# A change to a kernel

A Trainium2 kernel in raw Bass. Each change is traced through the code before it is run; then its result is given, and at the end why.

## The inputs

From the reference program:

~~~python
kernel_name = 'mk_sandwich_d1_jaxref_r8_5de0bf'
~~~

The reference program's inputs, by name, type and shape:

~~~text
L0_attn_x: float32 [4, 1024, 128]
L0_attn_ln_g: float32 [128]
L0_attn_ln_b: float32 [128]
L0_attn_wq: float32 [128, 1024]
L0_attn_bq: float32 [1024]
L0_attn_wk: float32 [128, 1024]
L0_attn_bk: float32 [1024]
L0_attn_wv: float32 [128, 1024]
L0_attn_bv: float32 [1024]
L0_attn_w0: float32 [1024, 128]
L0_attn_b0: float32 [128]
L0_ffn_router_w: float32 [8, 128]
L0_ffn_lora_down: float32 [8, 16, 128]
L0_ffn_lora_up: float32 [8, 128, 16]
~~~

## The kernel

This version passes the check below. Parts that the changes do not touch are left out, as marked.

~~~python
import concourse.bass as bass
from concourse import mybir
from contextlib import ExitStack
def sandwich_kernel(nc, x, ln_gb, w_pairs, qk_bias, bv, w0, b0, router_t, down_t, up_r, out, sums_dram):
    fp32, fp32r, bf16 = mybir.dt.float32, mybir.dt.float32r, mybir.dt.bfloat16
    ALU = mybir.AluOpType
    ACT = mybir.ActivationFunctionType
    AX = mybir.AxisListType
    P = 128
    T, E = x.shape
    B = 4
    S = T // B
    QB = S // P
    HD = w0.shape[0]
    D = 64
    PAIRS = HD // P
    N = B * PAIRS
    HALF = S // 2
    EXPERTS = router_t.shape[1]
    RANK = P // EXPERTS
    EPS = 1e-5
    SCALE = D ** -0.5
    MASKED = -1e30
    TILES = [[(0, 7, 512, 0)], [(0, 6, 512, 0)], [(0, 5, 512, 0)],
             [(0, 1, 256, 0)], [(0, 4, 512, 0)], [(0, 3, 512, 0)], [(0, 2, 384, 0), (0, 0, 128, 384)],
             [(1, 7, 512, 0)], [(1, 6, 384, 0), (1, 4, 128, 384)], [(1, 5, 256, 0)]]
    STEPS = len(TILES)
    T_STEPS = [range(0, 3), range(3, 7), range(7, 10)]
    BLOCKS = [[(0, 512, 512, 0, False)], [(0, 0, 512, 0, True)], [(1, 512, 512, 0, False)],
              [(1, 128, 384, 0, True), (3, 384, 128, 384, True)], [(2, 512, 512, 0, False)], [(3, 512, 512, 0, False)],
              [(2, 256, 256, 0, True), (6, 768, 256, 256, True)],
              [(4, 512, 512, 0, True)], [(5, 640, 384, 0, True), (7, 896, 128, 384, True)]]
    BLOCK_STEPS = len(BLOCKS)
    S_STEPS = [(1, range(3, 6)), (1, range(6, 9)), (2, range(0, 3))]
    ORDER = ["STSTTS", "STTSTTS", "STSTTS"]
    RING = 5
# ... lines 37 to 43 stand in the diff
        found = []
        c, i = divmod(t, PAIRS) if t >= 0 else (0, -1)
        after, before = 1 <= c < B and t < N, 0 <= c < B - 1 and t >= 0
        x, y = ((1, 0), (1, 0), (0, 1))[g]
        if t == -2:
            x = (1, 0, 1)[g]
        if t + 2 < N:
            found.append(((("q", t + 2, 0), ("k", t + 2, 0), ("v", (t + 2) // 2, t % 2))[g], x))
        if g == 0:
            if 2 <= t < N:
                found.append((("out", t - 2, 0), y))
            if 1 <= t < N:
                found.insert(0, (("sum", t - 1, 0), "sc"))
            if t == 0:
                found.insert(0, (("c0", 0, 0), "sc"))
        if g == 2 and -1 <= t < N - 1:
            found.insert(0, (("m", t + 1, 0), "sc"))
# ... lines 61 to 71 left out
    USE = {}
    count = {"sc": 0, 0: 0, 1: 0}
    filled = {}
# ... lines 75 to 80 left out
    filled[N, 0] = dict(count)
# ... lines 82 to 95 left out
    with ctx:
# ... lines 97 to 100 left out
        def sem(name):
            return ctx.enter_context(nc.semaphore(name))
# ... lines 103 to 107 left out
        ones = sb("ones", [P, D])
# ... lines 109 to 111 left out
        router_sb = sb("router_sb", [P, EXPERTS])
        down_sb = sb("down_sb", [P, P])
        up_sb = sb("up_sb", [P, E])
        up_gated = sb("up_gated", [P, E])
        both_ways = sb("both_ways", [P, E])
        minus_half = sb("minus_half", [P, QB])
        earlier = sb("earlier", [P, EXPERTS, EXPERTS])
        own = sb("own", [P, EXPERTS])
        bias_col = sb("bias_col", [P, PAIRS, 2])
        w0_sb = sb("w0_sb", [P, PAIRS, E])
        wqk_high, wqk_low = (sb(f"wqk_{i}", [P, PAIRS, 2, P], fp32r) for i in ("high", "low"))
        wv_high, wv_low = (sb(f"wv_{i}", [P, PAIRS, P], fp32r) for i in ("high", "low"))
        x_high, x_low = (sb(f"x_{i}", [P, S], fp32r) for i in ("high", "low"))
# ... lines 125 to 128 left out
        total = sb("total", [P, 2, 2, 2, HALF])
# ... lines 130 to 137 left out
        inv_sums = sb("inv_sums", [P, 4, 4])
        inv_row = sb("inv_row", [P, S])
        o_raw = [sb(f"o_raw{i}", [P, S]) for i in range(2)]
        o_norm = sb("o_norm", [P, S])
        acc = [sb(f"acc{i}", [P, QB, E]) for i in range(2)]
        gate = sb("gate", [P, 8, EXPERTS])
        rank8 = sb("rank8", [P, 2, EXPERTS, EXPERTS])
        first_tok = sb("first_tok", [P, P])
        x_a = sb("x_a", [P, QB, E])
        y_a = sb("y_a", [P, QB, E])
        z_a = x_a
        x_b = sb("x_b", [P, QB, E])
        res_b = sb("res_b", [P, QB, E])
        u_b = sb("u_b", [P, QB, E])
        u_t = sb("u_t", [P, S])
        stats = [sb(f"stats{i}", [P, QB, 6]) for i in range(5)]
        moments = [sb(f"moments{i}", [P, QB, 4]) for i in range(5)]
        sc = ps("sc", [P, 3, HALF])
        st = [ps(f"st{i}", [P, 2, HALF]) for i in range(2)]
        po = ps("po", [P, HALF])
        s_small, s_const, s_w_high, s_w_low = (sem(n) for n in ("s_small", "s_const", "s_w_high", "s_w_low"))
        s_w = [sem("s_w_first"), sem("s_w_rest")]
        s_x = [sem("s_x_first"), sem("s_x_second")]
        s_xa, s_xb, s_cols, s_zero = sem("s_xa"), sem("s_xb"), sem("s_cols"), sem("s_zero")
        s_link, s_pool_link, s_zt_out = sem("s_link"), sem("s_pool_link"), sem("s_zt_out")
        s_least = sem("s_least")
        s_var, s_root = sem("s_var"), sem("s_root")
        s_ya0 = sem("s_ya0")
        s_ya, s_y, s_z0, s_z, s_zt = sem("s_ya"), sem("s_y"), sem("s_z0"), sem("s_z"), sem("s_zt")
        s_xt, s_xhigh, s_xlow = sem("s_xt"), sem("s_xhigh"), sem("s_xlow")
        s_r, s_x1, s_u, s_ut_out, s_first = sem("s_r"), sem("s_x1"), sem("s_u"), sem("s_ut_out"), sem("s_first")
# ... lines 169 to 177 stand in the diff
        s_high = sem("s_high")
        s_score, s_max, s_shift, s_shift_row = (sem(n) for n in ("s_score", "s_max", "s_shift", "s_shift_row"))
# ... lines 180 to 185 stand in the diff
        def reach(eng, semaphore, count):
            if count > 0:
                eng.wait_ge(semaphore, count)
        def at(*use):
            bank, _ = USE[use]
            return sc[:, SPOT[use], :] if bank == "sc" else st[bank][:].rearrange("p h q -> p (h q)")
        def wait_filled(eng, *use):
            bank, index = USE[use]
            eng.wait_ge(s_fill[bank], index + 1)
        def wait_taken(eng, *use):
            bank, index = USE[use]
            eng.wait_ge(s_free[bank], index + 1)
        def root_count(norm, c):
            order = ROOTS
            for b in range(B):
                for _, _, n, ahead in ROOT_TIMES:
                    of = b + 1 if ahead else b - 1
                    if 0 <= of < B and (n > 1 or of > 0):
# ... lines 204 to 209 stand in the diff
            return ring[:, ring_count(n, s) % RING]
        def ring_count(n, s):
            return n * len(SUMMED) + SUMMED.index(s)
        SUMS = sum(len(TILES[s]) for s in SUMMED)
        def sums_before(s):
            return sum(len(TILES[k]) for k in SUMMED if k < s)
        def half_of(s):
            return TILES[s][0][0]
        @block.sync
        def _(sp):
            flat = sums_dram.rearrange("h p i -> (h p i)").rearrange("(g q) -> g q", g=4)
            def load_x(dst, c, done):
                sp.dma_start(dst[:], x[bass.ds(c * S, S), :].rearrange("(t p) e -> p t e", p=P)).then_inc(done, 16)
            def load_weights(first, count):
                sp.dma_start(wt[:, first:first + count, :],
                             w_pairs[first:first + count, :, :].rearrange("a p n -> p a n")).then_inc(s_w[first > 0], 16)
# ... lines 226 to 233 left out
            def gather_sums(n):
                wait_taken(sp, "sum", n, 0)
# ... lines 236 to 239 left out
            def spread_sums(n):
                sp.wait_ge(s_inv, n + 1)
                reach(sp, s_inv_row, 32 * n)
                sp.dma_start(flat.rearrange("g (p i) -> p g i", p=P), inv_sums[:]).then_inc(s_inv_out, 16)
                sp.wait_ge(s_inv_out, 16 * (n + 1))
# ... lines 245 to 249 left out
            for half in range(2):
                sp.dma_start(x_a[:, 4 * half:4 * half + 4, :],
                             x[bass.ds(half * HALF, HALF), :].rearrange("(t p) e -> p t e", p=P)).then_inc(s_x[half], 16)
            for dst, src in ((ln_col[:], ln_gb), (bias_col[:], qk_bias.rearrange("a p n -> p a n"))):
                sp.dma_start(dst, src).then_inc(s_cols, 16)
            load_weights(0, 2)
            load_weights(2, 6)
            for dst, src in ((router_sb[:], router_t), (both_ways[:], down_t), (up_sb[:], up_r),
                             (b0_row[:], b0.to_broadcast([P, E])),
                             (w0_sb[:], w0.rearrange("(a p) e -> p a e", p=P))):
                sp.dma_start(dst, src).then_inc(s_small, 16)
# ... lines 261 to 282 left out
            sp.wait_ge(s_res, B - 1)
            sp.dma_start(out[(B - 2) * S:(B - 1) * S, :].rearrange("(t p) e -> p t e", p=P), res_b[:]).then_inc(s_out, 16)
            for a in range(2):
                sp.wait_ge(s_last, a + 1)
                sp.dma_start(out[bass.ds((B - 1) * S + a * HALF, HALF), :].rearrange("(t p) e -> p t e", p=P),
                             y_a[:, 4 * a:4 * a + 4, :]).then_inc(s_out, 16)
            sp.wait_ge(s_out, 16 * (B + 1))
        @block.gpsimd
        def _(pool):
# ... lines 292 to 294 left out
            nc.gpsimd.memset(ones[:], 1.0).then_inc(s_const, 1)
# ... lines 296 to 310 left out
            def roots_of(norm, count, part=slice(0, QB)):
                mean, variance, root, moved = (moments[norm][:, part, a:a + 1].rearrange("p t o -> p (t o)") for a in range(4))
                pool.wait_ge(s_var, count)
                pool_link(nc.gpsimd.tensor_tensor(root, variance, minus_half[:, part], ALU.pow))
                nc.gpsimd.tensor_tensor(moved, mean, root, ALU.mult).then_inc(s_root, 1)
            def shifts(n):
# ... lines 317 to 320 left out
                nc.gpsimd.tensor_tensor(shift[:, :, 1, :], least[:, :, QB:], shift[:, :, 0, :], ALU.subtract).then_inc(s_shift, 1)
            def start_acc(c):
# ... lines 323 to 325 left out
                nc.gpsimd.tensor_tensor(acc[c % 2][:], y_a[:], b0_row[:].unsqueeze(1).to_broadcast([P, QB, E]),
                                        ALU.add).then_inc(s_y, 1)
            def add_res(c):
                pool.wait_ge(s_n3, c + 1)
                nc.gpsimd.tensor_tensor(res_b[:], res_b[:], x_b[:], ALU.add).then_inc(s_res, 1)
            def add(n, s):
                half = half_of(s)
                pool.wait_ge(s_exp, STEPS * n + s + 1)
                pool.wait_ge(s_pv, STEPS * n + FIRST[half] + 1)
                for k, (_, _, w, col) in enumerate(TILES[s]):
                    reach(pool, s_add, SUMS * n + sums_before(s) + k)
                    so_far = total[:, half, n % 2, :, 0:w]
                    nc.gpsimd.tensor_tensor(so_far, so_far, tile_of(n, s)[:, :, col:col + w], ALU.add).then_inc(s_add, 1)
            def normalise(n):
                pool.wait_ge(s_inv_row, 32 * (n + 1))
                pool.wait_ge(s_o, 2 * n + 2)
                if n:
                    wait_filled(pool, "out", n - 1, 0)
                nc.gpsimd.tensor_tensor(o_norm[:], o_raw[n % 2][:], inv_row[:], ALU.mult).then_inc(s_norm, 1)
# ... lines 345 to 350 left out
            def gate_constants():
# ... lines 352 to 355 left out
                nc.gpsimd.affine_select(out=own[:], in_=own[:], compare_op=ALU.is_ge, fill=0.0, base=RANK - 1,
                                        pattern=[[RANK, EXPERTS]], channel_multiplier=-1).then_inc(s_const, 1)
            def halves_of_masks():
                pool.wait_ge(s_const, 3)
                for h in range(2):
                    rows = slice(h * D, (h + 1) * D)
# ... lines 362 to 382 left out
            nc.gpsimd.tensor_copy(bv_wide, bv_col[:].unsqueeze(2).to_broadcast([P, PAIRS, P])).then_inc(s_bvw, 1)
            for t in SLOTS:
                c, i = divmod(t, PAIRS) if t >= 0 else (0, -1)
                after, before = 1 <= c < B and t < N, 0 <= c < B - 1 and t >= 0
                for g in range(3):
                    for slot, stretch, norm, ahead in ROOT_TIMES:
                        if (slot, stretch) == (i, g) and (before if ahead else after):
                            roots_of(norm, root_count(norm, c + 1 if ahead else c - 1))
# ... lines 391 to 394 left out
                    if (i, g) == (3, 1) and after:
                        pool.wait_ge(s_xb, 16 * c)
                        pool.wait_ge(s_r, c)
                        nc.gpsimd.tensor_tensor(x_b[:], x_b[:], res_b[:], ALU.add).then_inc(s_x1, 1)
                    if (i, g) == (5, 1) and before:
                        start_acc(c + 1)
                    for s in T_STEPS[g]:
                        if 0 <= t < N and s in SUMMED and (t, s) not in LAST_SUMS:
                            add(t, s)
                        if s == 4 and -1 <= t < N - 1:
# ... lines 405 to 416 stand in the diff
            made = {}
            def need(semaphore, count):
                if count > made.get(semaphore, 0):
                    made[semaphore] = count
                    pe.wait_ge(semaphore, count)
            def need_taken(*use):
                bank, index = USE[use]
                need(s_free[bank], index + 1)
            def next_use(use):
                bank, index = USE[use]
                need(s_free[bank], index)
                if bank == "sc":
# ... lines 429 to 435 left out
            def turn_four(src, a, bank):
                for j in range(4):
                    last = nc.tensor.transpose(bank[:, j * P:(j + 1) * P], src[:, 4 * a + j, :], ident[:])
                return last
            def project(weight, n):
# ... lines 441 to 445 left out
                high, low = wqk_high[:, p, weight, :], wqk_low[:, p, weight, :]
                for c in range(2):
                    if not b:
                        need(s_xlow, c + 1)
                    dst, tokens = at(*use)[:, c * HALF:(c + 1) * HALF], slice(c * HALF, (c + 1) * HALF)
# ... lines 451 to 454 left out
            def project_v(n, part):
# ... lines 456 to 461 left out
                high, low = (w[:, p:p + 2, :].rearrange("p a c -> p (a c)") for w in (wv_high, wv_low))
                for a in range(4):
                    t = 4 * part + a
                    dst, tokens = at("v", n, part)[:, a * 2 * P:(a + 1) * 2 * P], slice(t * P, (t + 1) * P)
# ... lines 466 to 469 left out
            def score(n, s):
# ... lines 471 to 477 left out
                rows = [slice(h * D, (h + 1) * D) for h in range(2)]
# ... lines 479 to 487 left out
            def score_t(n, s):
                half = half_of(s)
# ... lines 490 to 496 left out
                rows = [slice(h * D, (h + 1) * D) for h in range(2)]
# ... lines 498 to 519 left out
            def weigh(n, s):
                half = half_of(s)
                need(s_exp, STEPS * n + s + 1)
                if s in FIRST:
                    need(s_o, 2 * n + half)
                if s == 0:
                    need_taken("v", n // 2, 1)
                for k, (_, j, w, col) in enumerate(TILES[s]):
                    for h in range(2):
                        c0 = (n % 2) * P + h * D
                        last = nc.tensor.matmul(po[h * D:(h + 1) * D, 0:w], v_sb[(n // 2) % 2][:, j, c0:c0 + D],
                                                tile_of(n, s)[:, h, col:col + w], start=(s in FIRST),
                                                stop=(s in LAST and k + 1 == len(TILES[s])))
                last.then_inc(s_pv, 1)
            def sum_up(n):
                need(s_add, SUMS * (n + 1))
                for half in range(2):
                    for h in range(2):
                        g = 2 * half + h
                        last = nc.tensor.matmul(at("sum", n, 0)[32 * g:32 * g + 32, :], ones[:, 0:32], total[:, half, n % 2, h, :],
                                                start=True, stop=True)
# ... lines 541 to 558 stand in the diff
                                           ident_bf[:])
            def project_out(n):
                need(s_norm, n + 1)
                for t in range(QB):
                    last = nc.tensor.matmul(at("out", n, 0)[:, t * P:(t + 1) * P], o_norm[:, t * P:(t + 1) * P],
                                            w0_sb[:, n % PAIRS, :], start=True, stop=True)
                return last
            def project_up(a, bank):
                for j in range(4):
                    t = 4 * a + j
                    last = nc.tensor.matmul(bank[:, j * P:(j + 1) * P], u_t[:, t * P:(t + 1) * P], both_ways[:],
                                            start=True, stop=True)
                return last
            def fill(use, bank):
                kind, n, part = use
                next_use(use)
                dst = at(*use)
# ... lines 576 to 614 left out
            turn_four(z_a, 0, st[0][:, 0, :]).then_inc(s_zt, 1)
            need(s_z, 1)
            turn_four(z_a, 1, st[0][:, 1, :]).then_inc(s_xt, 1)
            for t in SLOTS:
                for g in range(3):
# ... lines 620 to 622 left out
                    blocks, tiles = iter(blocks), iter(T_STEPS[g])
                    for kind in ORDER[g]:
                        s = next(blocks if kind == "S" else tiles)
                        if kind == "S" and 0 <= t + ahead < N:
                            score(t + ahead, s)
                        if kind == "T" and 0 <= t < N:
                            score_t(t, s)
                    for use, bank in fills(t, g)[(t, g) == (-1, 2):]:
# ... lines 631 to 668 stand in the diff
            nc.scalar.activation(inv_sums[:, 0, 0:1], ones[:, 0:1], ACT.Exp)
            lines = [0]
            def take_z(src, tokens):
                lines[0] += 1
                nc.scalar.activation(src, src, ACT.Identity, bias=ln_col[:, 1:2], scale=ln_col[:, 0:1]).then_inc(s_zt_out, 1)
                act.wait_ge(s_zt_out, lines[0])
                nc.scalar.copy(x_high[:, tokens], src).then_inc(s_xhigh, 1)
            def norm_apply(norm, dst, src, tiles):
                m = moments[norm]
                for t in tiles:
                    last = nc.scalar.activation(dst[:, t, :], src[:, t, :], ACT.Identity, bias=m[:, t, 3:4],
                                                scale=m[:, t, 2:3])
                return last
            low, high = range(4), range(4, 8)
            def before_scores(b, place):
                if place == 6:
                    act.wait_ge(s_root, root_count(0, b))
                    act.wait_ge(s_y, b)
                    norm_apply(0, y_a, x_a, low)
                elif place == 7:
                    norm_apply(0, y_a, x_a, high).then_inc(s_ya, 1)
                elif place == 12:
                    act.wait_ge(s_root, root_count(1, b))
                    norm_apply(1, z_a, y_a, low)
                elif place == 13:
                    norm_apply(1, z_a, y_a, high).then_inc(s_z, 1)
            def after_scores(b, place):
                if place == 8:
                    act.wait_ge(s_root, root_count(2, b))
                    reach(act, s_out, 16 * b)
                    norm_apply(2, res_b, acc[b % 2], low)
                elif place == 9:
                    norm_apply(2, res_b, acc[b % 2], high).then_inc(s_r, 1)
                elif place == 14:
                    act.wait_ge(s_root, root_count(3, b))
                    norm_apply(3, u_b, x_b, low)
                elif place == 15:
                    norm_apply(3, u_b, x_b, high).then_inc(s_u, 1)
                elif place == 24:
                    act.wait_ge(s_root, root_count(4, b))
                    norm_apply(4, res_b, u_b, low)
                elif place == 25:
                    norm_apply(4, res_b, u_b, high).then_inc(s_n3, 1)
            def exponentials(n, s):
                w = in_width(s)
                act.wait_ge(s_st, STEPS * n + s + 1)
                if s in FIRST:
                    if n > 1:
                        wait_filled(act, "sum", n - 2, 0)
                    elif n == 1:
                        wait_taken(act, "c0", 0, 0)
                else:
                    r = ring_count(n, s) - RING
                    if r >= 0:
                        n0, k = divmod(r, len(SUMMED))
                        act.wait_ge(s_add, SUMS * n0 + sums_before(SUMMED[k]) + len(TILES[SUMMED[k]]))
                        act.wait_ge(s_pv, STEPS * n0 + SUMMED[k] + 1)
                    else:
                        act.wait_ge(s_w_low, 2)
                nc.scalar.activation(tile_of(n, s)[:, :, 0:w], st[s % 2][:, :, 0:w], ACT.Exp,
                                     scale=SCALE).then_inc(s_exp, 1)
            def take_o(n, half):
# ... lines 731 to 738 stand in the diff
            def gate_up(c):
                if c == 0:
                    act.wait_ge(s_small, 16 * 6)
                act.wait_ge(s_gate, c + 1)
                nc.scalar.activation(up_gated[:], up_sb[:], ACT.Copy, scale=gate[:, 7, 0:1]).then_inc(s_upg, 1)
            def take(use, bank):
                kind, n, part = use
                if kind not in ("q", "k", "v", "m", "sum", "z", "u", "mix"):
                    return
                wait_filled(act, *use)
                src = at(*use)
                if kind in ("q", "k"):
                    dst, w = (q_high, 0) if kind == "q" else (k_high, 1)
                    reach(act, s_st, STEPS * (n - 2))
                    nc.scalar.activation(dst[n % 3][:], src, ACT.Identity,
                                         bias=bias_col[:, n % PAIRS, w:w + 1]).then_inc(s_high, 1)
                elif kind == "v":
                    reach(act, s_pv, STEPS * (2 * n - 2))
                    last = nc.scalar.copy(v_sb[n % 2][:, 4 * part:4 * part + 4, :], src.rearrange("p (a c) -> p a c", a=4))
                    last.then_inc(s_free[bank], 1)
                elif kind == "m":
                    reach(act, s_shift_row, 32 * n)
                    nc.scalar.copy(shift_t[:], src.bitcast(bf16)[0:32, 0:P]).then_inc(s_free[bank], 1)
                elif kind == "sum":
                    reach(act, s_sums, 64 * n)
                    nc.scalar.copy(sums_row[:], src).then_inc(s_free[bank], 1)
                elif kind == "z":
                    take_z(src, slice(0, S))
# ... lines 767 to 773 stand in the diff
            act.wait_ge(s_x[0], 16)
            norm_apply(0, y_a, x_a, low).then_inc(s_ya0, 1)
            act.wait_ge(s_root, 2)
            act.wait_ge(s_x[1], 16)
            norm_apply(0, y_a, x_a, high).then_inc(s_ya, 1)
            act.wait_ge(s_root, 3)
            norm_apply(1, z_a, y_a, low).then_inc(s_z0, 1)
            act.wait_ge(s_root, 4)
            norm_apply(1, z_a, y_a, high).then_inc(s_z, 1)
            act.wait_ge(s_cols, 16 * 2)
            act.wait_ge(s_zt, 1)
            take_z(st[0][:, 0, :], slice(0, HALF))
            act.wait_ge(s_xt, 1)
            take_z(st[0][:, 1, :], slice(HALF, S))
            for t in SLOTS:
                c, i = divmod(t, PAIRS) if t >= 0 else (0, -1)
                after = 1 <= c < B and t < N
                for g in range(3):
                    if g == 0 and 1 <= t < N:
                        take_o(t - 1, 1)
                    if g == 2 and 0 <= t < N:
                        take_o(t, 0)
# ... lines 796 to 803 left out
                        gate_up(c - 1)
                    if t >= 0:
                        place = 3 * i + g
                        if c < B - 1:
                            before_scores(c + 1, place)
                        if 0 <= c - 1 < B - 1:
                            after_scores(c - 1, place)
# ... lines 811 to 839 stand in the diff
            def link(ins):
                links[0] += 1
                ins.then_inc(s_link, 1)
                dve.wait_ge(s_link, links[0])
            def norm_stats(norm, src, tiles):
                m = moments[norm]
                for t in tiles:
                    last = nc.vector.bn_stats(stats[norm][:, t, :], src[:, t, :])
                link(last)
                for t in tiles:
                    last = nc.vector.bn_aggr(m[:, t, 0:2], stats[norm][:, t, :])
                link(last)
                mean, variance = (m[:, tiles[0]:tiles[-1] + 1, a:a + 1].rearrange("p t o -> p (t o)") for a in range(2))
                nc.vector.tensor_scalar(mean, mean, -1.0, None, ALU.mult)
                return nc.vector.tensor_scalar(variance, variance, EPS, None, ALU.add)
# ... lines 855 to 876 left out
            def take_logits(bank, free, count):
                nc.vector.tensor_copy(gate[:, 0, :], bank).then_inc(free, 1)
                dve.wait_ge(free, count)
                nc.vector.tensor_reduce(gate[:, 1, 0:1], gate[:, 0, :], AX.X, ALU.max, negate=True).then_inc(s_lm, 1)
            def rank_logits(b):
                if b == 0:
                    dve.wait_ge(s_const, 5)
                mine = gate[:, 0, :].unsqueeze(2).to_broadcast([P, EXPERTS, EXPERTS])
# ... lines 885 to 891 left out
            def make_gate(c):
# ... lines 893 to 898 left out
                nc.vector.tensor_tensor(gate[:, 7, 0:1], gate[:, 6, 1:2], gate[:, 6, 2:3], ALU.mult).then_inc(s_gate, 1)
# ... lines 900 to 902 left out
            def take(use, bank):
# ... lines 904 to 906 left out
                src = at(*use)
                if kind in ("q", "k"):
                    high, low, w = (q_high, q_low, 0) if kind == "q" else (k_high, k_low, 1)
                    dve.wait_ge(s_high, 2 * n + w + 1)
                    nc.vector.scalar_tensor_tensor(out=low[n % 3][:], in0=src, scalar=bias_col[:, n % PAIRS, w:w + 1],
                                                   in1=high[n % 3][:].bitcast(fp32), op0=ALU.add,
                                                   op1=ALU.subtract).then_inc(s_free[bank], 1)
                    return
                if kind == "z":
                    dve.wait_ge(s_xhigh, n + 2)
                    nc.vector.tensor_tensor(x_low[:], src, x_high[:].bitcast(fp32), ALU.subtract).then_inc(s_free[bank], 1)
                    return
                wait_filled(dve, *use)
                if kind == "out":
                    dve.wait_ge(s_y, n // PAIRS + 1)
# ... lines 922 to 924 left out
                    nc.vector.tensor_tensor(a, src.rearrange("p (j e) -> p j e", e=E), a, ALU.add).then_inc(s_free[bank], 1)
                elif kind == "c0":
                    dve.wait_ge(s_small, 16 * 6)
                    nc.vector.tensor_copy(down_sb[:], src[:, E:E + P])
                    nc.vector.tensor_tensor(b0_row[:], src[:, 0:E], b0_row[:], ALU.add).then_inc(s_free[bank], 1)
                elif kind == "logit":
                    take_logits(src[:, 0:EXPERTS], s_free[bank], USE[use][1] + 1)
                elif kind == "up":
                    for a in range(2):
                        last = take_up(a, src[:, a * HALF:(a + 1) * HALF])
                    last.then_inc(s_free[bank], 1)
            def high_w(pairs, count):
                dve.wait_ge(s_w[count], 16)
                nc.vector.tensor_copy(wqk_high[:, pairs], wt[:, pairs, 0:2 * P].rearrange("p a (b c) -> p a b c", b=2))
                nc.vector.tensor_copy(wv_high[:, pairs], wt[:, pairs, 2 * P:]).then_inc(s_w_high, 1)
            low, high = range(4), range(4, 8)
# ... lines 941 to 944 left out
            norm_stats(0, x_a, low).then_inc(s_var, 1)
            dve.wait_ge(s_x[1], 16)
            norm_stats(0, x_a, high).then_inc(s_var, 1)
            high_w(slice(0, 2), 0)
            dve.wait_ge(s_ya0, 1)
            norm_stats(1, y_a, low).then_inc(s_var, 1)
            dve.wait_ge(s_ya, 1)
            norm_stats(1, y_a, high).then_inc(s_var, 1)
            high_w(slice(2, 8), 1)
            for a in range(2):
                half = slice(a * 512, (a + 1) * 512)
# ... lines 956 to 958 left out
            def before_scores(b, place):
# ... lines 960 to 962 left out
                elif place == 3:
                    norm_stats(0, x_a, high).then_inc(s_var, 1)
# ... lines 965 to 967 left out
                elif place == 10:
                    norm_stats(1, y_a, high).then_inc(s_var, 1)
            def after_scores(b, place):
                if place == 4:
                    wait_taken(dve, "out", PAIRS * (b + 1) - 1, 0)
                    norm_stats(2, acc[b % 2], low)
                elif place == 5:
                    norm_stats(2, acc[b % 2], high).then_inc(s_var, 1)
                elif place == 11:
                    dve.wait_ge(s_x1, b + 1)
                    norm_stats(3, x_b, low)
                elif place == 12:
                    norm_stats(3, x_b, high).then_inc(s_var, 1)
                elif place == 18:
                    rank_logits(b)
                    make_gate(b)
                elif place == 21:
                    wait_taken(dve, "up", b, 0)
# ... lines 986 to 991 stand in the diff
                    ahead, blocks = S_STEPS[g]
                    for k, s in enumerate(blocks):
                        if 0 <= t + ahead < N:
                            maxima(t + ahead, s)
                        if (g, k) == (1, 0) and t >= 1:
                            dve.wait_ge(s_sums, 64 * t)
                            reach(dve, s_inv_out, 16 * (t - 1))
                            nc.vector.reciprocal(inv_sums[:], sums[:]).then_inc(s_inv, 1)
                    if g == 1 and -1 <= t < N - 1:
                        least_of_two(t + 1)
                    if t >= 0:
                        place = 3 * i + g
                        if c < B - 1:
                            before_scores(c + 1, place)
                        if 0 <= c - 1 < B - 1:
                            after_scores(c - 1, place)
                        if 0 <= c - 2 < B - 1:
                            after_scores(c - 2, place + 3 * PAIRS)
# ... lines 1010 to 1048 stand in the diff
    from concourse import mybir as mb
    from concourse.bass_utils import run_bass_kernel_spmd as run
    def a(name):
        return np.asarray(inputs[name])
    x = a("L0_attn_x")
    pairs = a("L0_attn_wq").shape[1] // 128
    def by_pair(w):
# ... lines 1056 to 1078 left out
~~~

## The check

Each version is built for the chip and then run in the instruction-level simulator with its race detector on. The run must end, and the outputs must be finite and agree with the reference within bounds. A version can fail by a data race, a semaphore race, a deadlock, NaN or inf, wrong values, a read of memory that it has not written, or a refusal by the build. The simulator fills memory that was never written with NaN and refuses most reads of bytes that still belong to an earlier tile. The race detector takes semaphore waits and drains, with what follows from them, as order. Queue order serves between TensorE's matmuls and transposes, except in the row-tile case below; on another engine it does not order a compute instruction's write after an earlier compute instruction's read, whatever the distance. It also counts as data races, when nothing orders them, two engines on one PSUM bank and 32-partition quadrant, reads included; two matmuls from different row tiles of one tiling mode into one bank and quadrant; and two Pool instructions in which different Q7 cores both read or both write the same 16 partitions, the cores being counted from each operand's start partition. A wait on an engine's compute instruction covers its earlier compute instructions. Most reads of SBUF or PSUM bytes last written under another tensor's name are refused, padding included.

## Change 1, to the kernel above

~~~diff
--- before.py
+++ after.py
@@ -37,7 +37,7 @@
     FIRST = [0, 7]
     LAST = [6, 9]
     SUMMED = [s for s in range(STEPS) if s not in FIRST]
-    LAST_SUMS = [(N - 1, 6), (N - 1, 8), (N - 1, 9)]
+    LAST_SUMS = [(N - 1, s) for s in (4, 5, 6, 8, 9)]
     def in_width(s):
         return sum(w for _, _, w, _ in TILES[s])
     def fills(t, g):
@@ -169,9 +169,10 @@
         s_lm, s_ge, s_gate, s_dg, s_upg, s_f = (sem(n) for n in ("s_lm", "s_ge", "s_gate", "s_dg", "s_upg", "s_f"))
         s_tail_free = sem("s_tail_free")
         s_n3, s_res, s_out = sem("s_n3"), sem("s_res"), sem("s_out")
-        s_last_sum, s_last_o, s_last_out, s_last_r, s_last_u, s_last_turn, s_last_logit, s_last_down, s_last_up, s_last_f, s_last = (
-            sem(n) for n in ("s_last_sum", "s_last_o", "s_last_out", "s_last_r", "s_last_u", "s_last_turn",
-                             "s_last_logit", "s_last_down", "s_last_up", "s_last_f", "s_last"))
+        s_last_add, s_last_sum, s_last_out, s_last_prev, s_last_r, s_last_u, s_last_turn, s_last_logit, s_last_down, s_last_up = (
+            sem(n) for n in ("s_last_add", "s_last_sum", "s_last_out", "s_last_prev", "s_last_r", "s_last_u", "s_last_turn",
+                             "s_last_logit", "s_last_down", "s_last_up"))
+        s_last_inv, s_last_f, s_last_n3, s_last = sem("s_last_inv"), sem("s_last_f"), sem("s_last_n3"), sem("s_last")
         s_bvw = sem("s_bvw")
         s_fill = {bank: sem(f"s_fill_{bank}") for bank in ("sc", 0, 1)}
         s_free = {bank: sem(f"s_free_{bank}") for bank in ("sc", 0, 1)}
@@ -180,6 +181,8 @@
         s_st, s_exp, s_pv, s_add = sem("s_st"), sem("s_exp"), sem("s_pv"), sem("s_add")
         s_o, s_sums, s_inv, s_inv_out, s_inv_row, s_norm = (
             sem(n) for n in ("s_o", "s_sums", "s_inv", "s_inv_out", "s_inv_row", "s_norm"))
+        added = [total[:, 0, (N - 1) % 2], total[:, 1, N % 2]]
+        by_head = [[sc[:, 1, :], sc[:, 2, :]], [st[1][:, 0, :], st[1][:, 1, :]]]
         block = ctx.enter_context(nc.Block())
         SLOTS = range(-2, N)
         ROOTS = 4
@@ -204,6 +207,8 @@
                         order += 1
                         if (n, of) == (norm, c):
                             return order
+        def last_root(norm, a):
+            return ROOTS + 5 * (B - 1) + 1 + [(2, 0), (3, 0), (2, 1), (3, 1), (4, 0), (4, 1)].index((norm, a))
         def tile_of(n, s):
             if s in FIRST:
                 return total[:, FIRST.index(s), n % 2]
@@ -405,12 +410,9 @@
                             shifts(t + 1)
                     if g == 1 and t >= 1:
                         normalise(t - 1)
-            count = ROOTS + 2 * (B - 1) + 3 * (B - 1)
-            for norm in range(2, 5):
-                for a in range(2):
-                    count += 1
-                    roots_of(norm, count, slice(4 * a, 4 * a + 4))
-                if norm == 3:
+            for norm, a in ((2, 0), (3, 0), (2, 1), (3, 1), (4, 0), (4, 1)):
+                roots_of(norm, last_root(norm, a), slice(4 * a, 4 * a + 4))
+                if (norm, a) == (2, 0):
                     add_res(B - 2)
         @block.tensor
         def _(pe):
@@ -541,18 +543,41 @@
                 return last
             def at_half(banks, t):
                 return banks[:, t // 4, t % 4 * P:(t % 4 + 1) * P]
-            def sum_last(half, steps):
-                if half == 0:
+            def last_half(a):
+                if a == 0:
                     need(s_max, 2 * BLOCK_STEPS * N)
-                    need(s_add, SUMS * (N - 1) + sums_before(6))
-                for s in steps:
-                    need(s_exp, STEPS * (N - 1) + s + 1)
-                    for k, (_, j, w, col) in enumerate(TILES[s]):
-                        for h in range(2):
-                            last = nc.tensor.matmul(sc[h * D:(h + 1) * D, half, 0:w], ones[:],
-                                                    tile_of(N - 1, s)[:, h, col:col + w], start=(s in FIRST),
-                                                    stop=(s in LAST and k + 1 == len(TILES[s])))
+                    need(s_free["sc"], filled[N, 0]["sc"])
+                else:
+                    need(s_last_inv, 1)
+                need(s_last_add, a + 1)
+                for j in range(4):
+                    for h in range(2):
+                        i = 8 * a + 2 * j + h
+                        last = nc.tensor.matmul(sc[:, 0, i:i + 1], added[a][:, h, j * P:(j + 1) * P], ones[:, 0:1],
+                                                start=True, stop=True)
                 last.then_inc(s_last_sum, 1)
+                if a == 1:
+                    out_before(a)
+                    need(s_exp, STEPS * N)
+                    need(s_free[1], filled[N, 0][1])
+                need(s_o, 2 * N - 1 + a)
+                for j in range(4):
+                    tokens = slice((4 * a + j) * P, (4 * a + j + 1) * P)
+                    for h in range(2):
+                        rows = slice(h * D, (h + 1) * D)
+                        last = nc.tensor.matmul(by_head[a][h][:, j * P:(j + 1) * P], o_raw[(N - 1) % 2][rows, tokens],
+                                                w0_sb[rows, (N - 1) % PAIRS, :], start=True, stop=True)
+                last.then_inc(s_last_out, 1)
+                if a == 0:
+                    out_before(a)
+            def out_before(a):
+                need(s_norm, N - 1)
+                need(s_exp, STEPS * N - 1)
+                need(s_free[0], filled[N, 0][0])
+                for t in range(4 * a, 4 * a + 4):
+                    last = nc.tensor.matmul(at_half(st[0], t), o_norm[:, t * P:(t + 1) * P], w0_sb[:, (N - 2) % PAIRS, :],
+                                            start=True, stop=True)
+                last.then_inc(s_last_prev, 1)
             def turn_shift(n):
                 need(s_shift, n + 1)
                 return nc.tensor.transpose(at("m", n, 0).bitcast(bf16)[0:32, 0:P], shift[:].rearrange("p h s i -> p (h s i)"),
@@ -631,38 +656,28 @@
                         if bank != "sc" and 0 <= t < N:
                             need(s_exp, STEPS * t + T_STEPS[g][-1] + (bank == T_STEPS[g][-1] % 2))
                         fill(use, bank)
+                    if (t, g) == (N - 1, 2):
+                        last_half(0)
                     if 0 <= t < N:
                         for s in T_STEPS[g]:
                             weigh(t, s)
-                            if (t, s) == (N - 1, 7):
-                                sum_last(0, (0, 6))
-            sum_last(1, (7, 8, 9))
-            b = B - 1
-            need(s_exp, STEPS * N - 1)
-            need(s_free[0], filled[N, 0][0])
-            need(s_norm, N - 1)
-            for t in range(QB):
-                nc.tensor.matmul(at_half(st[0], t), o_norm[:, t * P:(t + 1) * P], w0_sb[:, (N - 2) % PAIRS, :],
-                                 start=(t % 4 == 0), stop=False)
-            for a in range(2):
-                need(s_last_o, a + 1)
-                for t in range(4 * a, 4 * a + 4):
-                    last = nc.tensor.matmul(at_half(st[0], t), o_raw[(N - 1) % 2][:, t * P:(t + 1) * P],
-                                            w0_sb[:, (N - 1) % PAIRS, :], start=False, stop=(t % 4 == 3))
-                last.then_inc(s_last_out, 1)
-            need(s_exp, STEPS * N)
-            need(s_free[1], filled[N, 0][1])
-            for a in range(2):
-                need(s_last_u, a + 1)
-                turn_four(y_a, a, st[1][:, a, :]).then_inc(s_last_turn, 1)
+            last_half(1)
+            need(s_last_u, 1)
+            need(s_last_n3, 1)
+            turn_four(y_a, 0, sc[:, 1, :]).then_inc(s_last_turn, 1)
             need(s_first, B)
-            nc.tensor.matmul(sc[:, 0, 0:EXPERTS], first_tok[:], router_sb[:], start=True, stop=True).then_inc(s_last_logit, 1)
+            need(s_last_inv, 2)
+            nc.tensor.matmul(sc[:, 0, 16:16 + EXPERTS], first_tok[:], router_sb[:], start=True, stop=True).then_inc(s_last_logit, 1)
             need(s_upg, B)
-            nc.tensor.matmul(sc[:, 2, 0:E], down_sb[:], up_gated[:], start=True, stop=True).then_inc(s_last_down, 1)
+            nc.tensor.matmul(st[1][:, 0, 0:E], down_sb[:], up_gated[:], start=True, stop=True).then_inc(s_last_down, 1)
+            need(s_ut_out, 1)
+            need(s_dg, 1)
+            project_up(0, st[0][:, 0, :]).then_inc(s_last_up, 1)
+            need(s_last_u, 2)
+            need(s_last_n3, 2)
+            turn_four(y_a, 1, sc[:, 2, :]).then_inc(s_last_turn, 1)
             need(s_ut_out, 2)
-            need(s_dg, 1)
-            for a in range(2):
-                project_up(a, st[0][:, a, :]).then_inc(s_last_up, 1)
+            project_up(1, st[0][:, 1, :]).then_inc(s_last_up, 1)
         @block.scalar
         def _(act):
             act.wait_ge(s_const, 1)
@@ -731,8 +746,8 @@
                 act.wait_ge(s_pv, STEPS * n + LAST[half] + 1)
                 reach(act, s_norm, n - 1)
                 nc.scalar.copy(o_raw[n % 2][:, half * HALF:(half + 1) * HALF], po[:]).then_inc(s_o, 1)
-            def spread_first():
-                nc.scalar.copy(first_tok[:], u_t[:, 0:1].to_broadcast([P, P])).then_inc(s_first, 1)
+            def spread_first(src):
+                nc.scalar.copy(first_tok[:], src[:, 0:1].to_broadcast([P, P])).then_inc(s_first, 1)
             def exp_logits(c):
                 act.wait_ge(s_lm, c + 1)
                 nc.scalar.activation(gate[:, 2, :], gate[:, 0, :], ACT.Exp, bias=gate[:, 1, 0:1]).then_inc(s_ge, 1)
@@ -767,7 +782,7 @@
                 elif kind == "u":
                     nc.scalar.copy(u_t[:], src).then_inc(s_free[bank], 1)
                     wait_taken(act, *use)
-                    spread_first()
+                    spread_first(u_t)
                 elif kind == "mix":
                     nc.scalar.copy(both_ways[:], src[:, 0:E]).then_inc(s_free[bank], 1)
             act.wait_ge(s_root, 1)
@@ -811,29 +826,30 @@
                         if 0 <= c - 2 < B - 1:
                             after_scores(c - 2, place + 3 * PAIRS)
             b = B - 1
-            count = ROOTS + 5 * (B - 1)
             act.wait_ge(s_root, root_count(4, b - 1))
             norm_apply(4, res_b, u_b, range(QB)).then_inc(s_n3, 1)
+            take_o(N - 1, 1)
             act.wait_ge(s_y, B)
-            for a, tiles in enumerate((low, high)):
-                act.wait_ge(s_root, count + 1 + a)
-                norm_apply(2, y_a, acc[b % 2], tiles).then_inc(s_last_r, 1)
-            for a, tiles in enumerate((low, high)):
-                act.wait_ge(s_root, count + 3 + a)
-                norm_apply(3, y_a, x_a, tiles).then_inc(s_last_u, 1)
-            for a in range(2):
+            def apply_last(norm, a, src, done):
+                act.wait_ge(s_root, last_root(norm, a))
+                norm_apply(norm, y_a, src, range(4 * a, 4 * a + 2)).then_inc(done, 1)
+            def take_turned(a):
                 act.wait_ge(s_last_turn, a + 1)
-                nc.scalar.copy(u_t[:, a * HALF:(a + 1) * HALF], st[1][:, a, :]).then_inc(s_ut_out, 1)
                 if a == 0:
-                    act.wait_ge(s_ut_out, 1)
-                    spread_first()
+                    spread_first(sc[:, 1, :])
+                nc.scalar.copy(u_t[:, a * HALF:(a + 1) * HALF], sc[:, 1 + a, :]).then_inc(s_ut_out, 1)
+            apply_last(2, 0, acc[b % 2], s_last_r)
+            apply_last(3, 0, x_a, s_last_n3)
+            take_turned(0)
+            apply_last(2, 1, acc[b % 2], s_last_r)
             exp_logits(b)
             gate_up(b)
             act.wait_ge(s_last_down, 1)
-            nc.scalar.copy(both_ways[:], sc[:, 2, 0:E]).then_inc(s_dg, 1)
-            for a, tiles in enumerate((low, high)):
-                act.wait_ge(s_root, count + 5 + a)
-                norm_apply(4, y_a, y_a, tiles).then_inc(s_last_f, 1)
+            nc.scalar.copy(both_ways[:], st[1][:, 0, 0:E]).then_inc(s_dg, 1)
+            apply_last(3, 1, x_a, s_last_n3)
+            take_turned(1)
+            for a in range(2):
+                apply_last(4, a, y_a, s_last_f)
         @block.vector
         def _(dve):
             links = [0]
@@ -986,6 +1002,28 @@
                     norm_stats(4, u_b, low)
                 elif place == 22:
                     norm_stats(4, u_b, high).then_inc(s_var, 1)
+            def add_last(a):
+                n = N - 1
+                def add(dst, x, y):
+                    return nc.vector.tensor_tensor(dst, x, y, ALU.add)
+                spare = total[:, a, N % 2]
+                if a == 0:
+                    wait_filled(dve, "sum", N - 2, 0)
+                    dve.wait_ge(s_exp, STEPS * n + 6)
+                    link(add(spare, tile_of(n, 4), tile_of(n, 5)))
+                    dve.wait_ge(s_exp, STEPS * n + 7)
+                    link(add(spare[:, :, 0:384], spare[:, :, 0:384], tile_of(n, 6)[:, :, 0:384]))
+                    link(add(spare[:, :, 0:P], spare[:, :, 0:P], tile_of(n, 6)[:, :, 384:HALF]))
+                    dve.wait_ge(s_add, SUMS * n + sums_before(4))
+                    add(added[0], added[0], spare).then_inc(s_last_add, 1)
+                else:
+                    dve.wait_ge(s_exp, STEPS * n + 9)
+                    first, eighth = total[:, 1, n % 2], tile_of(n, 8)
+                    nc.vector.tensor_copy(spare[:, :, 384:HALF], first[:, :, 384:HALF])
+                    link(add(spare[:, :, 0:384], first[:, :, 0:384], eighth[:, :, 0:384]))
+                    link(add(spare[:, :, 0:P], spare[:, :, 0:P], eighth[:, :, 384:HALF]))
+                    dve.wait_ge(s_exp, STEPS * N)
+                    add(spare[:, :, 0:256], spare[:, :, 0:256], tile_of(n, 9)[:, :, 0:256]).then_inc(s_last_add, 1)
             for t in SLOTS:
                 c, i = divmod(t, PAIRS) if t >= 0 else (0, -1)
                 for g in range(3):
@@ -1010,39 +1048,62 @@
                     for use, bank in fills(t, g):
                         take(use, bank)
             b = B - 1
-            mine = o_raw[(N - 1) % 2]
-            for a, src in enumerate((mine[:, 0:HALF], po[:])):
-                half = slice(a * HALF, (a + 1) * HALF)
+            add_last(0)
+            add_last(1)
+            inverse = inv_sums[:].rearrange("p g i -> p (g i)")
+            def rows_of(buffer, a):
+                return buffer[:, 4 * a:4 * a + 4, :]
+            def take_out(a):
                 dve.wait_ge(s_last_sum, a + 1)
-                link(nc.vector.reciprocal(u_t[:, half], sc[:, a, :]))
-                dve.wait_ge(s_o, 2 * N - 1)
-                dve.wait_ge(s_pv, STEPS * N - 3 * (1 - a))
-                nc.vector.tensor_tensor(mine[:, half], src, u_t[:, half], ALU.mult).then_inc(s_last_o, 1)
-            wait_taken(dve, "out", N - 3, 0)
-            for a, tiles in enumerate((low, high)):
+                if a == 0:
+                    dve.wait_ge(s_inv_out, 16 * (N - 1))
+                    wait_taken(dve, "out", N - 3, 0)
+                nc.vector.reciprocal(inverse[:, 8 * a:8 * a + 8], sc[:, 0, 8 * a:8 * a + 8]).then_inc(s_last_inv, 1)
+                dve.wait_ge(s_last_inv, a + 1)
                 dve.wait_ge(s_last_out, a + 1)
-                rows = acc[b % 2][:, 4 * a:4 * a + 4, :]
+                rows = rows_of(acc[b % 2], a)
+                for h in range(2):
+                    for j in range(4):
+                        i = 8 * a + 2 * j + h
+                        last = nc.vector.scalar_tensor_tensor(out=rows[:, j, :], in0=by_head[a][h][:, j * P:(j + 1) * P],
+                                                              scalar=inverse[:, i:i + 1], in1=rows[:, j, :], op0=ALU.mult,
+                                                              op1=ALU.add)
+                    link(last)
+                dve.wait_ge(s_last_prev, a + 1)
                 link(nc.vector.tensor_tensor(rows, st[0][:, a, :].rearrange("p (j e) -> p j e", e=E), rows, ALU.add))
-                norm_stats(2, acc[b % 2], tiles).then_inc(s_var, 1)
+                norm_stats(2, acc[b % 2], (low, high)[a]).then_inc(s_var, 1)
+            def apply_last(norm, a, src):
+                dve.wait_ge(s_root, last_root(norm, a))
+                m = moments[norm]
+                for t in range(4 * a + 2, 4 * a + 4):
+                    last = nc.vector.tensor_scalar(y_a[:, t, :], src[:, t, :], m[:, t, 2:3], m[:, t, 3:4], ALU.mult, ALU.add)
+                return last
+            def residual(a):
+                link(apply_last(2, a, acc[b % 2]))
+                dve.wait_ge(s_last_r, a + 1)
+                link(nc.vector.tensor_tensor(rows_of(x_a, a), rows_of(x_a, a), rows_of(y_a, a), ALU.add))
+                norm_stats(3, x_a, (low, high)[a]).then_inc(s_var, 1)
+            take_out(0)
             dve.wait_ge(s_xa, 16 * B)
-            for a, tiles in enumerate((low, high)):
-                dve.wait_ge(s_last_r, a + 1)
-                rows = slice(4 * a, 4 * a + 4)
-                link(nc.vector.tensor_tensor(x_a[:, rows, :], x_a[:, rows, :], y_a[:, rows, :], ALU.add))
-                norm_stats(3, x_a, tiles).then_inc(s_var, 1)
+            residual(0)
+            take_out(1)
+            apply_last(3, 0, x_a).then_inc(s_last_u, 1)
             dve.wait_ge(s_last_logit, 1)
-            take_logits(sc[:, 0, 0:EXPERTS], s_tail_free, 1)
+            take_logits(sc[:, 0, 16:16 + EXPERTS], s_tail_free, 1)
             rank_logits(b)
             make_gate(b)
-            for a, tiles in enumerate((low, high)):
+            residual(1)
+            apply_last(3, 1, x_a).then_inc(s_last_u, 1)
+            for a in range(2):
                 dve.wait_ge(s_last_up, a + 1)
-                rows = y_a[:, 4 * a:4 * a + 4, :]
+                rows = rows_of(y_a, a)
                 link(nc.vector.tensor_tensor(rows, st[0][:, a, :].rearrange("p (j e) -> p j e", e=E), rows, ALU.add))
-                norm_stats(4, y_a, tiles).then_inc(s_var, 1)
+                norm_stats(4, y_a, (low, high)[a]).then_inc(s_var, 1)
             for a in range(2):
+                link(apply_last(4, a, y_a))
                 dve.wait_ge(s_last_f, a + 1)
-                rows = slice(4 * a, 4 * a + 4)
-                nc.vector.tensor_tensor(y_a[:, rows, :], y_a[:, rows, :], x_a[:, rows, :], ALU.add).then_inc(s_last, 1)
+                rows = rows_of(y_a, a)
+                nc.vector.tensor_tensor(rows, rows, rows_of(x_a, a), ALU.add).then_inc(s_last, 1)
 def kernel(**inputs):
     import numpy as np
     import concourse.bacc as bacc
~~~

### Trace

1. Hunks in order.
- LAST_SUMS: Pool drops (N-1, 4/5/6/8/9).
- Semaphores: s_last_o goes; s_last_add, s_last_prev, s_last_inv and s_last_n3 arrive.
- `added` views total; `by_head` views sc banks 1 and 2 and st[1] banks 0 and 1.
- `last_root` gives the new tail order of norms; Pool follows it, with add_res after (2,0).
- PE: `last_half` and `out_before` replace sum_last; the tail's turns move to sc[1] and sc[2], the logit to sc[0] columns 16 on, down to st[1][0].
- ACT: `spread_first(src)`, take_o(N-1,1), and half of each last norm's tiles.
- DVE: `add_last`, `take_out`, `residual`, and the other half of the tiles.

2. Sums. Do the dropped adds starve someone? exp(N-1,9) has ring index 7, so r points at step 3 of N-1: s_add SUMS*(N-1)+3. exp(N-1,8) points at step 2. Pool still adds steps 1, 2, 3, and sums_before(4) = 1+1+1 = 3, which is the DVE's `s_add` wait. The ring has 5 slots and SUMMED ends 4,5,6,8,9, so these five tiles keep separate slots and nothing later overwrites them. No starvation.

3. add_last arithmetic. Step 6 is (384 at 0),(128 at 384): spare[0:384] += tile[0:384], then spare[0:128] += tile[384:512]. Step 8 has the same split, and step 9 is 256 wide. All agree with TILES. Dependent adds are linked; the copy of 384:512 is disjoint and covered by the later increment. s_exp waits 10n+6, 10n+7, 10n+9 and 10N cover the tiles read.

4. Is spare still in use? It is total parity N%2, the parity of N-2. Its last readers are weigh and sum_up(N-2) on PE; `wait_filled(dve, "sum", N-2, 0)` covers both, weigh(N-2) being earlier on PE. added[0] doubles as tile_of(N-1,0), which weigh reads; Pool's add waited s_pv for it, and the DVE waits that s_add. For half 1, `first` is only read, so weigh(N-1,7), which now runs after last_half(0), sees it unchanged.

5. Could last_half(0), placed before weigh(N-1,7..9), deadlock? It needs:
- s_o 2N-1: take_o(N-1,0) opens ACT's g=2 and waits s_pv for step 6, weighed in g=1.
- s_last_add 1: the DVE loop's last takes wait for fills issued just before.
- s_exp 10N-1: exps 7 and 8 need s_st, already issued, and the s_pv and s_add values of step 2.
- s_norm N-1: Pool's normalise(N-2) ends its g=1 and needs sums of N-2.
None waits on weigh 7..9. Afterwards take_o(N-1,1) waits s_pv 10N, which follows.

6. PE banks in last_half. Sums are K=128 matmuls into sc[0] columns 0..7, then 8..15 after s_last_inv 1, so the DVE's reciprocal of the first half precedes the second write. s_max and s_free["sc"] clear all three sc banks of earlier readers. Products use rows 0:64 and 64:128, two row tiles: do they share a bank? h=0 goes to sc[1] or st[1][0], h=1 to sc[2] or st[1][1]. The Trainium skill's PSUM page forbids one bank for different row tiles; here banks differ. st[1] waits s_exp 10N and s_free[1]; st[0] waits exp 8 and s_free[0]. Each product has start and stop with its own columns, and clearing bits leaves data alone.

7. Layout. sums land with the token on the partition, i = 8a+2j+h; the DVE scales by_head[a][h] at column block j with inverse[:, i]. o_raw rows h*D match w0_sb rows. inverse is inv_sums as 16 columns; `s_inv_out, 16*(N-1)` covers the last DMA read of it. The stt has one PSUM tensor input, with acc in SBUF. The accumulation over h is linked after each h.

8. Order of norms. s_var on the DVE: take_out(0)=(2,0), residual(0)=(3,0), take_out(1)=(2,1), residual(1)=(3,1), then (4,0),(4,1). Pool's loop is identical, and last_root numbers ROOTS+5(B-1)+1 to +6 likewise. add_res between (2,0) and (3,0) waits s_n3 B-1, which ACT gives before take_o(N-1,1) and without any tail root. No cycle.

9. Does moving DVE work create a cycle? residual(0) waits s_last_r 1 from ACT, which follows take_o(N-1,1), which follows weigh 9; PE reaches that without take_out. last_half(1) wants s_last_add 2, given before take_out(0), and s_last_inv 1, given inside take_out(0). The logit wants s_first B from take_turned(0), which wants s_last_turn 1, from s_last_u 1 and s_last_n3 1. ACT's apply_last(2,1) wants root (2,1), after take_out(1), which the DVE passes before the logit. ACT's exp_logits and gate_up wait on the DVE gate, which precedes residual(1); residual(1) wants s_last_r 2, already given. It ends.

10. y_a split. ACT writes tiles 4a, 4a+1; the DVE 4a+2, 4a+3. Norm 3 rewrites y_a after the residual add read it: ACT waits root (3,a), whose s_var follows that add; the DVE links it. s_y B covers Pool's start_acc for ACT; the DVE's out takes for c=B-1 waited s_y B too. PE transposes after both s_last_u and s_last_n3. The later `rows` add waits s_last_up, which follows the transposes. The final add waits s_last_f and a link, so both tile pairs are in place before s_last.

11. Tail banks. sc[1] is transposed into after s_last_u 1, which follows take_out(0) and take_out(1) on the DVE; that also frees st[1][0] for down, and st[0][0], st[0][1] for project_up. The logit waits s_last_inv 2, so the bank is not under a DVE read. sc[2] was read only in take_out(0). ACT reads sc[1+a] after s_last_turn a+1, and st[1][0] after s_last_down. While the DVE adds st[0][0], PE may write st[0][1], another bank.

12. u_t and first_tok. The DVE no longer writes u_t. spread_first reads sc[1] column 0, the same token as u_t column 0; need(s_first, B) orders the logit. u_t's older readers on PE are earlier matmuls, covered by s_last_turn.

13. moments reuse. Pool writes columns 2 and 3 for norm 4 after s_var, which follows s_last_out 2 and so take_o(N-1,1), after ACT's last norm-4 apply for B-2. Norms 2 and 3 follow s_exp 10N. Lines 261-282 (the x_a reload) are left out; the DVE's `s_xa, 16 * B` still guards the first residual.

14. Weighing: no fault stands. The riskiest access is the DVE's overwriting of total's spare parity, closed by `wait_filled(dve, "sum", N - 2, 0)`; next is the reuse of sc[0] by the second sums, closed by `need(s_last_inv, 1)`. The forecast is that the version will pass.

Verdict before the run: it passes the check (chance of passing: 86 in 100).

### Result

The version passed the check.

## Why change 1 passed

A near version failed with a data race:

~~~text
PsumBankConflict: PSUM bank conflict (core 0): PE WRITE(sc) and the earlier DVE READ(sc) both use PSUM bank 0, partitions 0-31, and nothing orders them: the earlier instruction is DVE instruction #1271 and engine PE is only synchronized with DVE instructions through #1270.
Prior Instruction I-16085 : DVE Reciprocal wait:S[s_free_0]>=68 out=[dt.float32@inv_sums_set:[[16, 128], [1, 8]]] in=[dt.float32@sc_set:[[1536, 128], [1, 8]]]  update:S[s_link]++1
[cut]
~~~

From that version to this one:

~~~diff
--- before.py
+++ after.py
@@ -173,5 +173,5 @@
             sem(n) for n in ("s_last_add", "s_last_sum", "s_last_out", "s_last_prev", "s_last_r", "s_last_u", "s_last_turn",
                              "s_last_logit", "s_last_down", "s_last_up"))
-        s_last_f, s_last_n3, s_last = sem("s_last_f"), sem("s_last_n3"), sem("s_last")
+        s_last_inv, s_last_f, s_last_n3, s_last = sem("s_last_inv"), sem("s_last_f"), sem("s_last_n3"), sem("s_last")
         s_bvw = sem("s_bvw")
         s_fill = {bank: sem(f"s_fill_{bank}") for bank in ("sc", 0, 1)}
@@ -548,4 +548,6 @@
                     need(s_max, 2 * BLOCK_STEPS * N)
                     need(s_free["sc"], filled[N, 0]["sc"])
+                else:
+                    need(s_last_inv, 1)
                 need(s_last_add, a + 1)
                 for j in range(4):
@@ -665,4 +667,5 @@
             turn_four(y_a, 0, sc[:, 1, :]).then_inc(s_last_turn, 1)
             need(s_first, B)
+            need(s_last_inv, 2)
             nc.tensor.matmul(sc[:, 0, 16:16 + EXPERTS], first_tok[:], router_sb[:], start=True, stop=True).then_inc(s_last_logit, 1)
             need(s_upg, B)
@@ -1056,5 +1059,6 @@
                     dve.wait_ge(s_inv_out, 16 * (N - 1))
                     wait_taken(dve, "out", N - 3, 0)
-                link(nc.vector.reciprocal(inverse[:, 8 * a:8 * a + 8], sc[:, 0, 8 * a:8 * a + 8]))
+                nc.vector.reciprocal(inverse[:, 8 * a:8 * a + 8], sc[:, 0, 8 * a:8 * a + 8]).then_inc(s_last_inv, 1)
+                dve.wait_ge(s_last_inv, a + 1)
                 dve.wait_ge(s_last_out, a + 1)
                 rows = rows_of(acc[b % 2], a)
~~~

The risky spot is PSUM bank `sc[:, 0, :]`. `last_half(0)` puts its sums in columns 0 to 7, the DVE inverts them, then `last_half(1)` writes columns 8 to 15 of the same bank. Disjoint columns do not help: the check counts two engines on one bank and quadrant as a race, and the Trainium skill's PSUM page says a different address in the same bank and quadrant still collides.

`need(s_last_add, 2)` covers the DVE only up to the last add of `add_last(1)`; the next DVE compute is the first reciprocal. `need(s_last_inv, 1)`, fed by `.then_inc(s_last_inv, 1)` on that reciprocal, closes this.

The near version put the reciprocal only on `s_link`, which PE does not await here. Its message names DVE instruction #1271, a Reciprocal waiting `S[s_free_0]>=68`; of the two, only the a = 0 one carries a bank-0 wait, `wait_taken(dve, "out", N - 3, 0)`. PE was synchronized through #1270, which fits the last add. The PE instruction is cut, so `last_half(1)`'s first sum matmul is the likely partner.

On a chip. No chip run of this version is shown, and a pass in the simulator leaves that open.

The trace in hindsight. The forecast was right. Step 6 decided it, with "so the DVE's reciprocal of the first half precedes the second write", and step 14 named `need(s_last_inv, 1)`. Step 5 is false where it says "exps 7 and 8 need s_st, already issued, and the s_pv and s_add values of step 2": that holds for step 8 only. Step 7 is in `FIRST`, so its exponential takes `wait_filled(act, "sum", n - 2, 0)`, the sums of N-3; no cycle follows. "Already issued" there also leans on the body of `score_t`, left out. Step 13 leaves the x_a reload to left-out lines. The pass settles the deadlock doubts of steps 5 and 9 in the simulator.

To carry over. When a PSUM bank is refilled in other columns while another engine still reads the first ones, check that the writer's wait covers the read itself, not only that engine's instruction just before it.
